# A change to a kernel

A Trainium2 kernel in raw Bass. Each change is traced through the code before it is run; then its result is given, and at the end why.

## The inputs

From the reference program:

~~~python
kernel_name = 'mk_adj_preln_d2_adj_r2_321b0d'
_drawn_inputs = setup_inputs
def setup_inputs(seed: int=0):
    np.random.seed(seed)
    _w = jnp.asarray
    def _rec_inputs():
        import jax
        import jax.numpy as jnp
        _gk = jax.random.key(seed)
        x = -0.0002928 + 1 * jax.random.normal(jax.random.fold_in(_gk, 1), (8, 1024, 128), jnp.float32)
        _a = jax.random.bernoulli(jax.random.fold_in(_gk, 2), 0.015625, (8, 1024, 1024))
        adj = _a.astype(jnp.int32)
        return (x, adj)
    x, adj = _rec_inputs()
    def _L0_gnn_setup():
        import jax, jax.numpy as jnp
        import numpy as np
        IN_F = 128
        OUT_F = 128
        ALPHA = 0.2
        def _xavier(key, shape, gain=1.414):
            fan_in, fan_out = (shape[0], shape[1])
            limit = gain * np.sqrt(6.0 / (fan_in + fan_out))
            return jax.random.uniform(key, shape, jnp.float32, -limit, limit)
        key = jax.random.key(seed)
        k1, k2, k3, k4 = jax.random.split(key, 4)
        B, N = (8, 1024)
        h = jax.random.normal(k1, (B, N, IN_F), jnp.float32)
        adj = jax.random.randint(k2, (B, N, N), 0, 2, jnp.int32)
        W = _xavier(k3, (IN_F, OUT_F))
        a = _xavier(k4, (2 * OUT_F, 1))
        return {'h': h, 'adj': adj, 'W': W, 'a': a}
    _L0_gnn_all = _L0_gnn_setup()
    _L0_gnn_in = {k: v for k, v in _L0_gnn_all.items() if k in ('W', 'a')}
    del _L0_gnn_all
    def _L1_gnn_setup():
        import jax, jax.numpy as jnp
        import numpy as np
        NEG_INF = -1000000000.0
        LEAKY_SLOPE = 0.2
        key = jax.random.key(seed)
        k1, k2, k3, k4 = jax.random.split(key, 4)
        B, N, D_in, D_out = (8, 1024, 128, 128)
        x = jax.random.normal(k1, (B, N, D_in), dtype=jnp.float32)
        adj_matrix = jax.random.randint(k2, (B, N, N), 0, 2, dtype=jnp.int32)
        W = jax.random.normal(k3, (D_out, D_in), dtype=jnp.float32) / np.sqrt(D_in)
        a = jax.random.normal(k4, (1, 2 * D_out), dtype=jnp.float32) / np.sqrt(2 * D_out)
        return {'x': x, 'adj_matrix': adj_matrix, 'W': W, 'a': a}
    _L1_gnn_all = _L1_gnn_setup()
    _L1_gnn_in = {k: v for k, v in _L1_gnn_all.items() if k in ('W', 'a')}
    del _L1_gnn_all
    return {'x': x, 'adj': adj, 'L0_gnn_W': _L0_gnn_in['W'], 'L0_gnn_a': _L0_gnn_in['a'], 'L1_gnn_W': _L1_gnn_in['W'], 'L1_gnn_a': _L1_gnn_in['a']}
def setup_inputs(seed=0):
    import zlib
    import numpy as np
    out = dict(_drawn_inputs(seed))
    spreads = {}
    factors = {}
    for name, (base, spread) in spreads.items():
        noise = np.random.default_rng([zlib.crc32(name.encode()), seed]).standard_normal(out[name].shape)
        drawn = base * np.exp(spread * noise) if base else spread * noise
        out[name] = jnp.asarray(drawn.astype(out[name].dtype))
    for name, factor in factors.items():
        out[name] = (out[name] * factor).astype(out[name].dtype)
    return out
~~~

## The kernel

This version passes the check below. Parts that the changes do not touch are left out, as marked.

~~~python
from contextlib import ExitStack
import concourse.bass as bass
from concourse import mybir
P = 128
F32 = mybir.dt.float32
I32 = mybir.dt.int32
ALU = mybir.AluOpType
ACT = mybir.ActivationFunctionType
AX_X = mybir.AxisListType.X
SLOPE = 0.2
EPS = 1e-5
EMPTY = 2.0 ** -112
Q_SCALE = 2.0 ** 80
def gat_two_layers(nc, x, adj, w0, w0t, a0, w1, w1t, a1, r_rows, out):
    B, T, _, N = adj.shape
    D = x.shape[2]
    C = D + 1
    E = D + 2
    BANK = 512
    NB = 3
    LAST = 2 * B - 1
# ... lines 22 to 29 stand in the diff
    xv = x.rearrange("b (p t) d -> b p (t d)", t=T)
    ov = out.rearrange("b (p t) d -> b p (t d)", t=T)
    with ExitStack() as ctx:
        def sb(name, shape, dt=F32):
            return ctx.enter_context(nc.sbuf_tensor(name, shape, dt))
        def ps(name, shape):
            return ctx.enter_context(nc.psum_tensor(name, shape, F32))
        def sem(name):
            return ctx.enter_context(nc.semaphore(name))
        ident = sb("ident", [P, P])
        neg_half = sb("neg_half", [P, T])
        gate = sb("gate", [P, 1])
        rT = sb("rT", [T, P])
        act_gate = sb("act_gate", [P, 1])
        w_ext = sb("w_ext", [P, 2, E])
        w_tr = sb("w_tr", [P, 2, D])
        a_cols = sb("a_cols", [P, 2, 2])
        adj_sb = sb("adj_sb", [P, SLOTS * T * N], I32)
        x0 = sb("x0", [P, SLOTS * T * D])
        x1 = sb("x1", [P, SLOTS * T * D])
        stats = sb("stats", [P, T, 6])
        mean2 = sb("mean2", [P, T])
        mdiff = sb("mdiff", [P, T])
        m2sum = sb("m2sum", [P, T])
        negmean = sb("negmean", [P, T])
        shift = sb("shift", [P, T])
# ... lines 56 to 61 stand in the diff
        wh = sb("wh", [P, 2, T, C])
        ecol = sb("ecol", [P, T, 2])
        emax = sb("emax", [P, 1])
        cmax = sb("cmax", [P, 1])
        zrow = sb("zrow", [P, T])
        args = sb("args", [P, 3, T])
        sqr = sb("sqr", [P, 2, 3, T])
        row_r = sb("row_r", [P, 2, N])
        uniform = sb("uniform", [P, 2, C])
        pbuf = sb("pbuf", [P, T, N])
        accs = sb("accs", [P, T, C])
        rec = sb("rec", [P, T])
        hp = sb("hp", [P, T, D])
        ex = sb("ex", [P, T * D])
# ... lines 76 to 86 stand in the diff
        adj_in = [sem(f"adj_in{t}") for t in range(T)]
        const_set = sem("const_set")
        wa_done = sem("wa_done")
        wext_ready = sem("wext_ready")
        bn_done = sem("bn_done")
        halves_done = sem("halves_done")
        mean_ready = sem("mean_ready")
        vareps_ready = sem("vareps_ready")
        rstd_ready = sem("rstd_ready")
        shift_ready = sem("shift_ready")
        xn_ready = sem("xn_ready")
        tr_done = sem("tr_done")
        hT_ready = sem("hT_ready")
        prj_done = sem("prj_done")
        e_copied = sem("e_copied")
        wh_ready = sem("wh_ready")
        emax_ready = sem("emax_ready")
# ... lines 104 to 108 left out
        q_ready = sem("q_ready")
        r_spread = sem("r_spread")
        row0_ready = sem("row0_ready")
# ... lines 112 to 115 left out
        p_ready = sem("p_ready")
# ... lines 117 to 125 left out
        x1_ready = sem("x1_ready")
        out_stored = sem("out_stored")
        def wait_x(eng, b):
            if isinstance(b, int) and b < SLOTS:
                if b == 0:
                    eng.wait_ge(x_half, 16)
                eng.wait_ge(x_first[b], 16)
# ... lines 133 to 139 stand in the diff
            return x_at(buf, b).rearrange("p (t d) -> p t d", t=T)
        def adj_at(b, t):
            return adj_sb[:, bass.ds((b % SLOTS) * (T * N) + t * N, N)]
        def schedule(eng, stage, setup, last):
            def pair(b):
                stage(2 * b + 3, 1, 1, b, (0, b + 2), 0, (1, b + 1))
                stage(2 * b + 4, 0, 0, b + 3, (1, b), 1, (0, b + 4))
# ... lines 147 to 159 left out
        def first(n):
            return isinstance(n, int) and n == 0
        def stage_of_layer1(b):
            return LAST - 1 if isinstance(b, int) and b == B - 2 else 2 * b + 3
        def norm_is_late(n):
            return isinstance(n, int) and n in NORM_LATE
        block = ctx.enter_context(nc.Block())
        @block.sync
        def _(sp):
            def load_adj(b, t):
                sp.dma_start(adj_at(b, t), adj[b, t]).then_inc(adj_in[t], 16)
            def later_x(b):
                sp.wait_ge(x1_ready, b - SLOTS + 1)
                if not isinstance(b, int) or b > SLOTS:
                    sp.wait_ge(x_in, 16 * (b - SLOTS))
                sp.dma_start(x_at(x0, b), xv[b]).then_inc(x_in, 16)
            def next_adj(b, tiles):
                for t in tiles:
                    sp.wait_ge(adj_in[t], 16 * b)
                    load_adj(b, t)
            def later_adj(b, tiles):
                for t in tiles:
                    sp.wait_ge(p_ready, T * (2 * b + 3) + t + 1)
                    load_adj(b + SLOTS, t)
            def write_r(m):
                sp.wait_ge(rT_ready, m)
                sp.dma_start(r_rows, rT[:, :]).then_inc(r_written, 16)
            def spread_row(m, g):
                sp.wait_ge(r_written, 16 * m)
                sp.dma_start(row_r[:, g, :],
                             r_rows.rearrange("t p -> (t p)").partition_broadcast(P)
                             ).then_inc(row_in, 16)
            def load_row(m, g):
                write_r(m)
                spread_row(m, g)
# ... lines 195 to 210 stand in the diff
            next_adj(1, [4])
            spread_row(1, 1)
            next_adj(1, range(5, T))
            next_adj(2, range(5))
            load_row(2, 0)
            next_adj(2, range(5, T))
            later_x(3)
# ... lines 218 to 228 left out
            with sp.Fori(0, B - 5) as b:
# ... lines 230 to 236 left out
            for k in range(NB):
                sp.wait_ge(last_ready, k + 1)
                lo, hi = k * NB * D, (k * NB + tiles_in[k]) * D
                sp.dma_start(ov[B - 1][:, lo:hi],
                             x_at(x1, B - 1)[:, lo:hi]).then_inc(out_stored, 16)
            sp.wait_ge(out_stored, 16 * (B - 1 + NB))
        @block.gpsimd
# ... lines 244 to 258 stand in the diff
                nc.gpsimd.affine_select(out=ident[:, :], in_=ident[:, :],
                                        compare_op=ALU.not_equal, fill=1.0, base=0,
                                        pattern=[[-1, P]], channel_multiplier=1).then_inc(const_set, 1)
# ... lines 262 to 286 stand in the diff
                                     accum_out=hsum[:, :]).then_inc(hT_ready, 1)
            def exps(m, g):
                act.wait_ge(args_ready, m + 1)
                nc.scalar.activation(sqr[:, g, :, :], args[:, :, :], ACT.Exp).then_inc(sqr_ready, 1)
# ... lines 291 to 306 stand in the diff
            def scale_accs(e):
                if not (isinstance(e, int) and e == 0):
                    act.wait_ge(hp_free, e)
                act.wait_ge(rec_ready, e + 1)
                for t in range(T):
                    op = nc.scalar.activation(hp[:, t, :], accs[:, t, 0:D], ACT.Copy,
                                              scale=rec[:, t:t + 1])
                op.then_inc(hp_ready, 1)
            def elu_exp(e, b):
                act.wait_ge(hp_ready, e + 1)
                nc.scalar.activation(ex[:, :], hp[:, :, :].rearrange("p t d -> p (t d)"),
                                     ACT.Exp).then_inc(ex_ready, 1)
                act.wait_ge(ex_ready, b + 1)
                nc.scalar.activation(ex[:, :], ex[:, :], ACT.Relu, bias=1.0,
# ... lines 321 to 342 stand in the diff
                        elu_exp(n - 1, epi[1])
# ... lines 344 to 385 stand in the diff
                dve.wait_ge(prj_done, m + 1)
                full = prj[:, 0:2, 0:NB * E].rearrange("p b (s e) -> p b s e", e=E)[:, :, :, D:E]
                nc.vector.tensor_copy(ecol[:, 0:2 * NB, :].rearrange("p (b s) e -> p b s e", b=2),
                                      full).then_inc(e_copied, 1)
                part = prj[:, 2, 0:tiles_in[2] * E].rearrange("p (s e) -> p s e", e=E)[:, :, D:E]
                nc.vector.tensor_copy(ecol[:, 2 * NB:T, :], part).then_inc(e_copied, 1)
                nc.vector.tensor_scalar(uniform[:, g, 0:D], USUM, EMPTY, None,
# ... lines 393 to 398 stand in the diff
                dve.wait_ge(cmax_ready, m + 1)
                nc.vector.tensor_scalar(zrow[:, :], ecol[:, :, 0], cmax[:, 0:1], 0.0, ALU.add,
                                        ALU.max).then_inc(z_ready, 1)
                nc.vector.tensor_scalar(args[:, 0, :], ecol[:, :, 1], cmax[:, 0:1], 1.0 - SLOPE,
                                        ALU.subtract, ALU.mult)
                nc.vector.tensor_scalar(args[:, 1, :], ecol[:, :, 1], cmax[:, 0:1], SLOPE,
                                        ALU.subtract, ALU.mult)
                dve.wait_ge(z_ready, m + 1)
                nc.vector.tensor_scalar(args[:, 2, :], zrow[:, :], SLOPE - 1.0, None,
                                        ALU.mult).then_inc(args_ready, 1)
            def mask(n, g, l, b, t):
                if l == 0:
# ... lines 411 to 424 stand in the diff
                if k == 0 and not (isinstance(e, int) and e == 0):
                    dve.wait_ge(hp_ready, e)
                dve.wait_ge(acc_done, NB * e + k + 1)
                w = tiles_in[k]
                nc.vector.tensor_tensor(
                    accs[:, k * NB:k * NB + w, :],
                    acc[:, k, 0:w * C].rearrange("p (s c) -> p s c", c=C),
                    uniform[:, g, :].unsqueeze(1).to_broadcast([P, w, C]),
                    ALU.add).then_inc(acc_copied, 1)
            def take_acc(e, g):
                for k in range(NB):
                    copy_acc(e, g, k)
                dve.wait_ge(acc_copied, NB * e + NB)
                nc.vector.reciprocal(rec[:, :], accs[:, :, D]).then_inc(rec_ready, 1)
            def add_hp(e, l, b):
                hp_row = hp[:, :, :].rearrange("p t d -> p (t d)")
                if l == 0:
                    dve.wait_ge(elu_ready, b + 1)
                    if not isinstance(b, int) or b >= SLOTS:
                        dve.wait_ge(out_stored, 16 * (b - SLOTS + 1))
                    nc.vector.scalar_tensor_tensor(x_at(x1, b), hp_row, 0.0, ex[:, :], ALU.max,
                                                   ALU.subtract).then_inc(hp_free, 1)
                else:
                    dve.wait_ge(hp_ready, e + 1)
                    nc.vector.tensor_tensor(x_at(x1, b), hp_row, x_at(x1, b),
                                            ALU.add).then_inc(hp_free, 1)
            def add_x0(e, l, b):
                if l == 0:
                    dve.wait_ge(hp_free, e + 1)
# ... lines 454 to 483 stand in the diff
                        mask(n, g, l, b, t)
                def residual(*parts):
                    if epi is not None:
                        for part in parts:
                            part(n - 1, *epi)
                def layernorm():
                    if norm is not None:
                        statistics(n + 2, *norm)
                        moments(n + 2)
                def prep_e():
                    if prep is not None:
                        copy_e(n + 1, 1 - g)
                def prep_args():
# ... lines 497 to 507 stand in the diff
                    take_acc(n - 1, 1 - g)
                    masks(2, 3, 4)
                    residual(add_hp)
                    masks(5, 6, 7)
                    return
                masks(*range(TAKE_AFTER + 1))
                take_acc(n - 1, 1 - g)
                prep_e()
                masks(4)
                prep_args()
                if norm_is_late(n):
                    residual(add_hp, add_x0)
                    layernorm()
                    masks(5, 6, 7)
                else:
                    layernorm()
                    masks(5)
                    residual(add_hp)
                    masks(6)
                    residual(add_x0)
                    masks(7)
            def last():
                x = x3_at(x1, B - 1)
                for k, w in enumerate(tiles_in):
                    lo = k * NB
                    copy_acc(LAST, 1, k)
                    dve.wait_ge(acc_copied, NB * LAST + k + 1)
                    nc.vector.reciprocal(rec[:, lo:lo + w], accs[:, lo:lo + w, D]).then_inc(rec_ready, 1)
                    dve.wait_ge(rec_ready, LAST + k + 1)
                    for t in range(lo, lo + w):
                        op = nc.vector.scalar_tensor_tensor(x[:, t, :], accs[:, t, 0:D],
                                                            rec[:, t:t + 1], x[:, t, :],
                                                            ALU.mult, ALU.add)
                    op.then_inc(last_ready, 1)
# ... lines 542 to 566 stand in the diff
                                     skip_group_check=True)
                nc.tensor.matmul(USUM, hsum[:, 0:1].to_broadcast([P, P]), w_ext[:, l, 0:D],
                                 start=False, stop=True, skip_group_check=True).then_inc(prj_done, 1)
            def spread_emax(m):
                pe.wait_ge(emax_ready, m + 1)
                nc.tensor.transpose(tp[:, 0:P], emax[:, 0:1].to_broadcast([P, P]),
                                    ident[:, :]).then_inc(emax_spread, 1)
            def spread_r(g):
                pe.wait_ge(sqr_ready, 1)
                for t in range(T):
                    mm = nc.tensor.transpose(tp[:, t * P:(t + 1) * P],
                                             sqr[:, g, 2, t:t + 1].to_broadcast([P, P]), ident[:, :])
                    if t % 4 == 3:
                        mm.then_inc(r_spread, 1)
            def turn_r(m, g):
                pe.wait_ge(sqr_ready, m + 1)
                nc.tensor.transpose(tp[0:T, 0:P], sqr[:, g, 2, :],
                                    ident[:, :]).then_inc(r_turned, 1)
            def keep_warm(count):
# ... lines 586 to 592 stand in the diff
                    pe.wait_ge(p_half, 1)
                else:
                    pe.wait_ge(p_ready, T * n + t + 1)
                for i, (k, s) in enumerate(bank_of):
                    if halved and i == T // 2:
                        pe.wait_ge(p_ready, 1)
                    if t == 0 and s == 0 and not (isinstance(n, int) and n == 0):
                        pe.wait_ge(acc_copied, NB * (n - 1) + k + 1)
                    mm = nc.tensor.matmul(acc[:, k, s * C:(s + 1) * C],
                                          pbuf[:, t, i * P:(i + 1) * P], wh[:, g, t, :],
                                          start=(t == 0 and s == 0), stop=(t == T - 1),
                                          skip_group_check=True)
                    if t == T - 1 and s == tiles_in[k] - 1:
                        mm.then_inc(acc_done, 1)
                if t == TAKE_AFTER:
                    mm.then_inc(p_used, 1)
            def attend_last(n, g):
                pe.wait_ge(wh_ready, T * n + T)
                for k, w in enumerate(tiles_in):
                    for t in range(LAST_SPLIT, T):
                        if k == 0:
                            pe.wait_ge(p_ready, T * n + t + 1)
                        for s in range(w):
                            i = k * NB + s
                            mm = nc.tensor.matmul(acc[:, k, s * C:(s + 1) * C],
                                                  pbuf[:, t, i * P:(i + 1) * P], wh[:, g, t, :],
                                                  start=False, stop=(t == T - 1),
                                                  skip_group_check=True)
                    mm.then_inc(acc_done, 1)
            def setup():
                pe.wait_ge(const_set, 4)
                keep_warm(WARM[0])
                pe.wait_ge(w_in, 96)
                for l in range(2):
                    mm = nc.tensor.matmul(prj[:, 0, 2 * l:2 * l + 2], w_tr[:, l, :], a_cols[:, l, :],
# ... lines 628 to 654 stand in the diff
                    tiles(*range(LAST_SPLIT))
                    attend_last(n, g)
                else:
                    project(n + 1, prep)
                    tiles(0)
                    spread_emax(n + 1)
                    tiles(1, 2)
                    turn_r(n + 1, 1 - g)
                    tiles(3, 4, 5, 6)
                    if norm is not None:
                        transposes(n + 2)
                    tiles(7)
            schedule(pe, stage, setup, lambda: None)
def kernel(x, adj, L0_gnn_W, L0_gnn_a, L1_gnn_W, L1_gnn_a):
# ... lines 669 to 675 left out
    w0, w1 = np.asarray(L0_gnn_W), np.asarray(L1_gnn_W)
    ins = {
        "x": x, "adj": adj,
        "w0": w0, "w0t": w0.T, "a0": np.asarray(L0_gnn_a).reshape(2, d).T,
        "w1": w1.T, "w1t": w1, "a1": np.asarray(L1_gnn_a).reshape(2, d).T,
# ... lines 681 to 693 left out
~~~

## The check

Each version is built for the chip and then run in the instruction-level simulator with its race detector on. The run must end, and the outputs must be finite and agree with the reference within bounds. A version can fail by a data race, a semaphore race, a deadlock, NaN or inf, wrong values, a read of memory that it has not written, or a refusal by the build. The simulator fills memory that was never written with NaN and refuses most reads of bytes that still belong to an earlier tile. The race detector takes semaphore waits and drains, with what follows from them, as order. Queue order serves between TensorE's matmuls and transposes, except in the row-tile case below; on another engine it does not order a compute instruction's write after an earlier compute instruction's read, whatever the distance. It also counts as data races, when nothing orders them, two engines on one PSUM bank and 32-partition quadrant, reads included; two matmuls from different row tiles of one tiling mode into one bank and quadrant; and two Pool instructions in which different Q7 cores both read or both write the same 16 partitions, the cores being counted from each operand's start partition. A wait on an engine's compute instruction covers its earlier compute instructions. Most reads of SBUF or PSUM bytes last written under another tensor's name are refused, padding included.

## Change 1, to the kernel above

~~~diff
--- before.py
+++ after.py
@@ -22,8 +22,8 @@
     SLOTS = 3
     TAKE_AFTER = 3
     LAST_SPLIT = T // 2
-    DVE_SHARE = 5
-    WARM = (24, 10, 8, 8, 10)
+    HALF = T // 2
+    WARM = (24, 6, 4, 3)
     NORM_LATE = (1, LAST - 2)
     bank_of = [(i // NB, i % NB) for i in range(T)]
     tiles_in = [NB, NB, T - 2 * NB]
@@ -56,6 +56,8 @@
         between = sb("between", [P, T])
         vareps = sb("vareps", [P, T])
         rstd = sb("rstd", [P, T])
+        rstd0 = sb("rstd0", [P, T])
+        q_rstd = sb("q_rstd", [P, T])
         xn = sb("xn", [P, T, D])
         hT = sb("hT", [P, T * P])
         hsum = sb("hsum", [P, 1])
@@ -76,11 +78,23 @@
         acc = ps("acc", [P, NB, BANK])
         prj = ps("prj", [P, NB, BANK])
         tp = ps("tp", [P, 2 * BANK])
+        HSUM0 = prj[:, NB - 1, tiles_in[-1] * E + D:tiles_in[-1] * E + D + 1]
         USUM = prj[:, NB - 1, tiles_in[-1] * E:tiles_in[-1] * E + D]
         w_in = sem("w_in")
         x_half = sem("x_half")
+        bn_half = sem("bn_half")
+        mean0_sum = sem("mean0_sum")
+        mean0_ready = sem("mean0_ready")
+        pool_halves = sem("pool_halves")
+        pool_means = sem("pool_means")
+        rstd0_ready = sem("rstd0_ready")
         xn_dve = sem("xn_dve")
-        row0_dve = sem("row0_dve")
+        tr_half = sem("tr_half")
+        hT_dve = sem("hT_dve")
+        hsum_done = sem("hsum_done")
+        hsum_ready = sem("hsum_ready")
+        usum_done = sem("usum_done")
+        q_rstd_ready = sem("q_rstd_ready")
         p_half = sem("p_half")
         x_first = [sem(f"x_first{b}") for b in range(SLOTS)]
         x_in = sem("x_in")
@@ -133,7 +147,7 @@
             else:
                 eng.wait_ge(x_in, 16 * (b - SLOTS + 1))
         def xn_before(m):
-            return T * m - DVE_SHARE
+            return T * m - HALF
         def x_at(buf, b):
             return buf[:, bass.ds((b % SLOTS) * (T * D), T * D)]
         def x3_at(buf, b):
@@ -195,16 +209,15 @@
             def store(b):
                 sp.wait_ge(hp_free, stage_of_layer1(b) + 1)
                 sp.dma_start(ov[b], x_at(x1, b)).then_inc(out_stored, 16)
-            half = T * D // 2
-            sp.dma_start(x0[:, 0:half], xv[0][:, 0:half]).then_inc(x_half, 16)
-            sp.dma_start(x0[:, half:2 * half], xv[0][:, half:2 * half]).then_inc(x_first[0], 16)
+            sp.dma_start(x0[:, 0:HALF * D], xv[0][:, 0:HALF * D]).then_inc(x_half, 16)
+            sp.dma_start(w_tr[:, 0, :], w0t).then_inc(w_in, 16)
+            sp.dma_start(a_cols[:, 0, :], a0).then_inc(w_in, 16)
+            sp.dma_start(w_ext[:, 0, 0:D], w0).then_inc(w_in, 16)
             sp.dma_start(x_at(x0, 1), xv[1]).then_inc(x_first[1], 16)
-            for l, (w, wt, a) in enumerate(((w0, w0t, a0), (w1, w1t, a1))):
-                sp.dma_start(w_tr[:, l, :], wt).then_inc(w_in, 16)
-                sp.dma_start(a_cols[:, l, :], a).then_inc(w_in, 16)
-                sp.dma_start(w_ext[:, l, 0:D], w).then_inc(w_in, 16)
+            for t in range(HALF):
+                load_adj(0, t)
             sp.dma_start(x_at(x0, 2), xv[2]).then_inc(x_first[2], 16)
-            for t in range(T):
+            for t in range(HALF, T):
                 load_adj(0, t)
             next_adj(1, range(4))
             write_r(1)
@@ -244,15 +257,36 @@
         def _(pool):
             def normaliser(m):
                 pool.wait_ge(vareps_ready, m + 1)
-                if not isinstance(m, int) or m > 0:
+                if not isinstance(m, int) or m > 1:
                     pool.wait_ge(xn_ready, xn_before(m))
-                if isinstance(m, int) and m == 1:
-                    pool.wait_ge(xn_dve, DVE_SHARE)
                 nc.gpsimd.tensor_tensor(rstd[:, :], vareps[:, :], neg_half[:, :],
                                         ALU.pow).then_inc(rstd_ready, 1)
-                pool.wait_ge(rstd_ready, m + 1)
+                pool.wait_ge(rstd_ready, m)
                 nc.gpsimd.tensor_tensor(shift[:, :], negmean[:, :], rstd[:, :],
                                         ALU.mult).then_inc(shift_ready, 1)
+            def variance(m):
+                pool.wait_ge(bn_done, m + 1)
+                nc.gpsimd.tensor_tensor(mdiff[:, :], stats[:, :, 1], stats[:, :, 4],
+                                        ALU.subtract).then_inc(pool_halves, 1)
+                nc.gpsimd.tensor_tensor(m2sum[:, :], stats[:, :, 2], stats[:, :, 5],
+                                        ALU.add).then_inc(pool_halves, 1)
+                pool.wait_ge(pool_halves, 3 * m + 2)
+                nc.gpsimd.tensor_tensor(between[:, :], mdiff[:, :], mdiff[:, :],
+                                        ALU.mult).then_inc(pool_means, 1)
+                nc.gpsimd.tensor_scalar(m2sum[:, :], m2sum[:, :], D * EPS, 1.0 / D, ALU.add,
+                                        ALU.mult).then_inc(pool_means, 1)
+                pool.wait_ge(pool_means, 4 * m + 2)
+                nc.gpsimd.tensor_scalar(between[:, :], between[:, :], 0.25, None,
+                                        ALU.mult).then_inc(pool_means, 1)
+                pool.wait_ge(pool_means, 4 * m + 3)
+                nc.gpsimd.tensor_tensor(vareps[:, :], m2sum[:, :], between[:, :],
+                                        ALU.add).then_inc(vareps_ready, 1)
+            def centre(m):
+                nc.gpsimd.tensor_tensor(mean2[:, :], stats[:, :, 1], stats[:, :, 4],
+                                        ALU.add).then_inc(pool_halves, 1)
+                pool.wait_ge(pool_halves, 3 * m)
+                nc.gpsimd.tensor_scalar(negmean[:, :], mean2[:, :], -0.5, None,
+                                        ALU.mult).then_inc(pool_means, 1)
             def setup():
                 nc.gpsimd.memset(ident[:, :], 0.0).then_inc(const_set, 1)
                 pool.wait_ge(const_set, 1)
@@ -262,25 +296,45 @@
                 nc.gpsimd.memset(neg_half[:, :], -0.5).then_inc(const_set, 1)
                 nc.gpsimd.memset(uniform[:, :, D:C], EMPTY * N).then_inc(const_set, 1)
                 pool.wait_ge(const_set, 4)
-                normaliser(0)
+                variance(0)
+                pool.wait_ge(vareps_ready, 1)
+                nc.gpsimd.tensor_tensor(rstd0[:, :], vareps[:, :], neg_half[:, :],
+                                        ALU.pow).then_inc(rstd0_ready, 1)
+                pool.wait_ge(rstd0_ready, 1)
+                pool.wait_ge(xn_ready, HALF)
+                pool.wait_ge(xn_dve, HALF)
+                pool.wait_ge(bn_done, 2)
+                centre(1)
+                variance(1)
                 normaliser(1)
-                normaliser(2)
             def stage(n, g, l, b, epi, prep, norm):
-                if norm is not None and not first(n):
+                if norm is not None:
                     normaliser(n + 2)
             schedule(pool, stage, setup, lambda: None)
         @block.scalar
         def _(act):
             def normalise(m, l, b):
-                if not isinstance(m, int) or m > 0:
-                    act.wait_ge(tr_done, m)
-                act.wait_ge(shift_ready, m + 1)
+                act.wait_ge(tr_done, m)
+                act.wait_ge(shift_ready, m)
                 nc.scalar.activation(act_gate[:, :], shift[:, 0:1], ACT.Copy)
                 src = x3_at(x1 if l else x0, b)
-                for t in range(DVE_SHARE if isinstance(m, int) and m == 0 else 0, T):
+                for t in range(T):
                     nc.scalar.activation(xn[:, t, :], src[:, t, :], ACT.Identity,
                                          bias=shift[:, t:t + 1],
                                          scale=rstd[:, t:t + 1]).then_inc(xn_ready, 1)
+            def centre_first():
+                act.wait_ge(mean0_ready, 1)
+                src = x3_at(x0, 0)
+                for t in range(HALF):
+                    nc.scalar.activation(xn[:, t, :], src[:, t, :], ACT.Relu,
+                                         bias=negmean[:, t:t + 1]).then_inc(xn_ready, 1)
+            def copy_hT_first():
+                act.wait_ge(tr_half, 1)
+                nc.scalar.activation(hT[:, 0:HALF * P], tp[:, 0:HALF * P],
+                                     ACT.Copy).then_inc(hT_ready, 1)
+            def copy_hsum_first():
+                act.wait_ge(hsum_done, 1)
+                nc.scalar.activation(hsum[:, :], HSUM0, ACT.Copy).then_inc(hsum_ready, 1)
             def copy_hT(m):
                 act.wait_ge(tr_done, m + 1)
                 nc.scalar.activation(hT[:, :], tp[:, :], ACT.Relu,
@@ -291,16 +345,23 @@
                 act.wait_ge(sqr_ready, m + 1)
                 nc.scalar.mul(wh[:, g, :, D], sqr[:, g, 1, :], Q_SCALE).then_inc(q_ready, 1)
             def scale_wh(m, g, tiles):
-                act.wait_ge(q_ready, m + 1)
+                first_batch = isinstance(m, int) and m == 0
+                if first_batch:
+                    act.wait_ge(q_rstd_ready, 1)
+                else:
+                    act.wait_ge(q_ready, m + 1)
                 for t in tiles:
                     k, s = bank_of[t]
+                    scale = q_rstd[:, t:t + 1] if first_batch else wh[:, g, t, D:C]
                     nc.scalar.activation(wh[:, g, t, 0:D], prj[:, k, s * E:s * E + D], ACT.Copy,
-                                         scale=wh[:, g, t, D:C]).then_inc(wh_ready, 1)
+                                         scale=scale).then_inc(wh_ready, 1)
             def copy_r(m, g):
                 if isinstance(m, int) and m == 0:
-                    act.wait_ge(r_spread, 1)
-                    nc.scalar.activation(row_r[:, g, 0:N // 2], tp[:, 0:N // 2],
-                                         ACT.Copy).then_inc(row0_ready, 1)
+                    for k in range(2):
+                        act.wait_ge(r_spread, k + 1)
+                        half = slice(k * N // 2, (k + 1) * N // 2)
+                        nc.scalar.activation(row_r[:, g, half], tp[:, half],
+                                             ACT.Copy).then_inc(row0_ready, 1)
                 else:
                     act.wait_ge(r_turned, m)
                     nc.scalar.activation(rT[:, :], tp[0:T, 0:P], ACT.Copy).then_inc(rT_ready, 1)
@@ -321,22 +382,34 @@
                                      scale=-1.0).then_inc(elu_ready, 1)
             def rows(m, g):
                 exps(m, g)
-                if isinstance(m, int) and m == 0:
-                    scale_wh(m, g, range(2))
-                    copy_r(m, g)
-                    scale_wh(m, g, range(2, T))
-                else:
-                    scale_wh(m, g, range(4))
-                    copy_r(m, g)
-                    scale_wh(m, g, range(4, T))
+                scale_wh(m, g, range(4))
+                copy_r(m, g)
+                scale_wh(m, g, range(4, T))
             def setup():
-                normalise(0, 0, 0)
-                copy_hT(0)
+                half = slice(HALF * D, T * D)
+                nc.scalar.dma_start(x0[:, half], xv[0][:, half]).then_inc(x_first[0], 16)
+                nc.scalar.dma_start(w_tr[:, 1, :], w1t).then_inc(w_in, 16)
+                nc.scalar.dma_start(a_cols[:, 1, :], a1).then_inc(w_in, 16)
+                nc.scalar.dma_start(w_ext[:, 1, 0:D], w1).then_inc(w_in, 16)
+                centre_first()
+                copy_hT_first()
+                exps(0, 0)
+                copy_hsum_first()
+                scale_wh(0, 0, range(1))
+                copy_r(0, 0)
+                scale_wh(0, 0, range(1, 3))
                 normalise(1, 0, 1)
-                rows(0, 0)
+                scale_wh(0, 0, range(3, T - 1))
                 copy_hT(1)
-                normalise(2, 0, 2)
+                scale_wh(0, 0, range(T - 1, T))
             def stage(n, g, l, b, epi, prep, norm):
+                if first(n):
+                    exps(1, 1 - g)
+                    copy_r(1, 1 - g)
+                    normalise(2, *norm)
+                    scale_wh(1, 1 - g, range(T))
+                    copy_hT(2)
+                    return
                 if epi is not None:
                     scale_accs(n - 1)
                     if epi[0] == 0:
@@ -344,42 +417,63 @@
                 if prep is not None:
                     rows(n + 1, 1 - g)
                 if norm is not None:
-                    if not first(n):
-                        normalise(n + 2, *norm)
+                    normalise(n + 2, *norm)
                     copy_hT(n + 2)
             schedule(act, stage, setup, lambda: None)
         @block.vector
         def _(dve):
+            def means_first(lo, hi, k):
+                dve.wait_ge(bn_half, 1) if k == 0 else dve.wait_ge(bn_done, 1)
+                nc.vector.tensor_tensor(mean2[:, lo:hi], stats[:, lo:hi, 1], stats[:, lo:hi, 4],
+                                        ALU.add).then_inc(mean0_sum, 1)
+                dve.wait_ge(mean0_sum, k + 1)
+                nc.vector.tensor_scalar(negmean[:, lo:hi], mean2[:, lo:hi], -0.5, None,
+                                        ALU.mult).then_inc(mean0_ready, 1)
+            def statistics_first():
+                src = x3_at(x0, 0)
+                dve.wait_ge(x_half, 16)
+                nc.vector.memset(gate[:, :], 0.0)
+                for t in range(HALF):
+                    st = nc.vector.bn_stats(stats[:, t, :], src[:, t, :])
+                st.then_inc(bn_half, 1)
+                means_first(0, HALF, 0)
+                dve.wait_ge(x_first[0], 16)
+                nc.vector.memset(gate[:, :], 0.0)
+                for t in range(HALF, T):
+                    st = nc.vector.bn_stats(stats[:, t, :], src[:, t, :])
+                st.then_inc(bn_done, 1)
+                means_first(HALF, T, 1)
+                dve.wait_ge(mean0_ready, 2)
+                for t in range(HALF, T):
+                    nc.vector.tensor_scalar(xn[:, t, :], src[:, t, :], negmean[:, t:t + 1], 0.0,
+                                            ALU.add, ALU.max).then_inc(xn_dve, 1)
             def statistics(m, l, b):
                 if l:
                     dve.wait_ge(x1_ready, b + 1)
-                elif isinstance(b, int) and b == 0:
-                    dve.wait_ge(x_half, 16)
                 else:
                     wait_x(dve, b)
+                if isinstance(m, int) and m <= 2:
+                    dve.wait_ge(vareps_ready, m)
                 nc.vector.memset(gate[:, :], 0.0)
                 src = x3_at(x1 if l else x0, b)
                 for t in range(T):
-                    if l == 0 and isinstance(b, int) and b == 0 and t == T // 2:
-                        dve.wait_ge(x_first[0], 16)
                     st = nc.vector.bn_stats(stats[:, t, :], src[:, t, :])
                 st.then_inc(bn_done, 1)
             def moments(m):
                 dve.wait_ge(bn_done, m + 1)
-                if not isinstance(m, int) or m > 0:
-                    dve.wait_ge(shift_ready, m)
+                dve.wait_ge(shift_ready, m - 1)
                 nc.vector.tensor_tensor(mdiff[:, :], stats[:, :, 1], stats[:, :, 4],
                                         ALU.subtract).then_inc(halves_done, 1)
                 nc.vector.scalar_tensor_tensor(m2sum[:, :], stats[:, :, 2], D * EPS, stats[:, :, 5],
                                                ALU.add, ALU.add).then_inc(halves_done, 1)
                 nc.vector.tensor_tensor(mean2[:, :], stats[:, :, 1], stats[:, :, 4],
                                         ALU.add).then_inc(halves_done, 1)
-                dve.wait_ge(halves_done, 3 * m + 3)
+                dve.wait_ge(halves_done, 3 * m - 3)
                 nc.vector.scalar_tensor_tensor(between[:, :], mdiff[:, :], 0.25, mdiff[:, :],
                                                ALU.mult, ALU.mult).then_inc(mean_ready, 1)
                 nc.vector.tensor_scalar(negmean[:, :], mean2[:, :], -0.5, None,
                                         ALU.mult).then_inc(mean_ready, 1)
-                dve.wait_ge(mean_ready, 2 * m + 2)
+                dve.wait_ge(mean_ready, 2 * m - 2)
                 nc.vector.scalar_tensor_tensor(vareps[:, :], m2sum[:, :], 1.0 / D, between[:, :],
                                                ALU.mult, ALU.add).then_inc(vareps_ready, 1)
             def copy_e(m, g):
@@ -393,6 +487,23 @@
                                         ALU.mult).then_inc(e_copied, 1)
                 dve.wait_ge(e_copied, 3 * m + 3)
                 nc.vector.tensor_reduce(emax[:, :], ecol[:, :, 1], AX_X, ALU.max).then_inc(emax_ready, 1)
+            def copy_e_first():
+                dve.wait_ge(prj_done, 1)
+                dve.wait_ge(rstd0_ready, 1)
+                for lo, hi, k0, k1 in ((0, 2 * NB, 0, 2), (2 * NB, T, 2, NB)):
+                    w = (hi - lo) // (k1 - k0)
+                    raw = prj[:, k0:k1, 0:w * E].rearrange("p b (s e) -> p b s e", e=E)[:, :, :, D:E]
+                    by = rstd0[:, lo:hi].rearrange("p (b s) -> p b s", b=k1 - k0)
+                    nc.vector.tensor_tensor(
+                        ecol[:, lo:hi, :].rearrange("p (b s) e -> p b s e", b=k1 - k0), raw,
+                        by.unsqueeze(3).to_broadcast([P, k1 - k0, w, 2]),
+                        ALU.mult).then_inc(e_copied, 1)
+                dve.wait_ge(e_copied, 2)
+                nc.vector.tensor_reduce(emax[:, :], ecol[:, :, 1], AX_X, ALU.max).then_inc(emax_ready, 1)
+            def uniform_first():
+                dve.wait_ge(usum_done, 1)
+                nc.vector.tensor_scalar(uniform[:, 0, 0:D], USUM, EMPTY, None,
+                                        ALU.mult).then_inc(e_copied, 1)
             def exp_args(m):
                 dve.wait_ge(emax_spread, m + 1)
                 nc.vector.tensor_reduce(cmax[:, :], tp[:, 0:P], AX_X, ALU.max).then_inc(cmax_ready, 1)
@@ -411,14 +522,16 @@
                     dve.wait_ge(adj_in[t], 16 * (b + 1))
                 if not first(n) and t == 0:
                     dve.wait_ge(p_used, n)
-                if t == 0:
+                if first(n):
+                    dve.wait_ge(row0_ready, 2)
+                elif t == 0:
                     dve.wait_ge(row_in, 16 * n)
                 nc.vector.scalar_tensor_tensor(pbuf[:, t, :], row_r[:, g, :],
                                                sqr[:, g, 0, t:t + 1], adj_at(b, t),
                                                ALU.max, ALU.min).then_inc(p_ready, 1)
             def mask_part(g, b, t, cols):
                 dve.wait_ge(adj_in[t], 16)
-                return nc.vector.scalar_tensor_tensor(pbuf[:, t, cols], row_r[:, g, cols],
+                return nc.vector.scalar_tensor_tensor(pbuf[:, t, cols], tp[:, cols],
                                                       sqr[:, g, 0, t:t + 1],
                                                       adj_at(b, t)[:, cols], ALU.max, ALU.min)
             def copy_acc(e, g, k):
@@ -454,30 +567,25 @@
                     nc.vector.tensor_tensor(x_at(x1, b), x_at(x1, b), x_at(x0, b),
                                             ALU.add).then_inc(x1_ready, 1)
             def setup():
-                statistics(0, 0, 0)
-                moments(0)
-                statistics(1, 0, 1)
+                statistics_first()
                 dve.wait_ge(wa_done, 1)
                 nc.vector.tensor_copy(w_ext[:, :, D:E],
                                       prj[:, 0, 0:4].rearrange("p (l e) -> p l e", l=2)
                                       ).then_inc(wext_ready, 1)
-                dve.wait_ge(shift_ready, 1)
-                for t in range(DVE_SHARE):
-                    nc.vector.tensor_scalar(xn[:, t, :], x3_at(x0, 0)[:, t, :], rstd[:, t:t + 1],
-                                            shift[:, t:t + 1], ALU.mult,
-                                            ALU.add).then_inc(xn_dve, 1)
-                moments(1)
-                statistics(2, 0, 2)
-                moments(2)
-                copy_e(0, 0)
+                dve.wait_ge(tr_done, 1)
+                nc.vector.tensor_copy(hT[:, HALF * P:T * P],
+                                      tp[:, HALF * P:T * P]).then_inc(hT_dve, 1)
+                statistics(1, 0, 1)
+                copy_e_first()
                 exp_args(0)
+                dve.wait_ge(q_ready, 1)
+                nc.vector.tensor_tensor(q_rstd[:, :], wh[:, 0, :, D], rstd0[:, :],
+                                        ALU.mult).then_inc(q_rstd_ready, 1)
+                dve.wait_ge(r_spread, 1)
+                mask_part(0, 0, 0, slice(0, N // 2)).then_inc(p_half, 1)
                 dve.wait_ge(r_spread, 2)
-                nc.vector.tensor_copy(row_r[:, 0, N // 2:N],
-                                      tp[:, N // 2:N]).then_inc(row0_dve, 1)
-                dve.wait_ge(row0_ready, 1)
-                mask_part(0, 0, 0, slice(0, N // 2)).then_inc(p_half, 1)
-                dve.wait_ge(row0_dve, 1)
                 mask_part(0, 0, 0, slice(N // 2, N)).then_inc(p_ready, 1)
+                uniform_first()
             def stage(n, g, l, b, epi, prep, norm):
                 def masks(*tiles):
                     for t in tiles:
@@ -497,11 +605,13 @@
                     if prep is not None:
                         exp_args(n + 1)
                 if first(n):
-                    masks(1, 2)
+                    masks(1, 2, 3)
+                    layernorm()
+                    masks(4)
                     prep_e()
-                    masks(3)
+                    masks(5)
                     prep_args()
-                    masks(4, 5, 6, 7)
+                    masks(6, 7)
                     return
                 if isinstance(n, int) and n == LAST:
                     masks(0, 1)
@@ -542,25 +652,55 @@
             schedule(dve, stage, setup, last)
         @block.tensor
         def _(pe):
+            def turn(t):
+                return nc.tensor.transpose(tp[:, t * P:(t + 1) * P], xn[:, t, :], ident[:, :])
+            def transposes_first():
+                for t in range(HALF):
+                    pe.wait_ge(xn_ready, t + 1)
+                    mm = turn(t)
+                mm.then_inc(tr_half, 1)
+                keep_warm(WARM[2])
+                for t in range(HALF, T):
+                    pe.wait_ge(xn_dve, t - HALF + 1)
+                    mm = turn(t)
+                mm.then_inc(tr_done, 1)
             def transposes(m):
                 if isinstance(m, int) and m == 1:
-                    pe.wait_ge(row0_dve, 1)
-                    pe.wait_ge(row0_ready, 1)
-                elif not isinstance(m, int) or m > 1:
+                    pe.wait_ge(p_ready, 1)
+                    pe.wait_ge(row0_ready, 2)
+                else:
                     pe.wait_ge(rT_ready, m - 1)
-                if not (isinstance(m, int) and m == 0):
-                    pe.wait_ge(xn_ready, xn_before(m + 1))
-                for t in [*range(DVE_SHARE, T), *range(DVE_SHARE)]:
-                    if isinstance(m, int) and m == 0 and t < DVE_SHARE:
-                        pe.wait_ge(xn_dve, t + 1)
-                    elif isinstance(m, int) and m == 0:
-                        pe.wait_ge(xn_ready, t - DVE_SHARE + 1)
-                    mm = nc.tensor.transpose(tp[:, t * P:(t + 1) * P], xn[:, t, :], ident[:, :])
+                pe.wait_ge(xn_ready, xn_before(m + 1))
+                for t in range(T):
+                    mm = turn(t)
                 mm.then_inc(tr_done, 1)
+            def project_first():
+                pe.wait_ge(wext_ready, 1)
+                pe.wait_ge(hT_ready, 1)
+                for t, (k, s) in enumerate(bank_of):
+                    if t == HALF:
+                        pe.wait_ge(hT_dve, 1)
+                    mm = nc.tensor.matmul(prj[:, k, s * E:(s + 1) * E], hT[:, t * P:(t + 1) * P],
+                                          w_ext[:, 0, :], start=(s == 0), stop=True,
+                                          skip_group_check=True)
+                mm.then_inc(prj_done, 1)
+            def hsum_first(tiles):
+                pe.wait_ge(rstd0_ready, 1)
+                for t in tiles:
+                    mm = nc.tensor.matmul(HSUM0, xn[:, t, :], rstd0[:, t:t + 1], start=False,
+                                          stop=True, skip_group_check=True)
+                if tiles[-1] == T - 1:
+                    mm.then_inc(hsum_done, 1)
+            def usum_first():
+                pe.wait_ge(hsum_ready, 1)
+                nc.tensor.matmul(USUM, hsum[:, 0:1].to_broadcast([P, P]), w_ext[:, 0, 0:D],
+                                 start=False, stop=True,
+                                 skip_group_check=True).then_inc(usum_done, 1)
             def project(m, l):
                 pe.wait_ge(hT_ready, m + 1)
-                if not isinstance(m, int) or m > 0:
-                    pe.wait_ge(wh_ready, T * m)
+                pe.wait_ge(wh_ready, T * m)
+                if isinstance(m, int) and m == 1:
+                    pe.wait_ge(e_copied, 3)
                 for t, (k, s) in enumerate(bank_of):
                     nc.tensor.matmul(prj[:, k, s * E:(s + 1) * E], hT[:, t * P:(t + 1) * P],
                                      w_ext[:, l, :], start=(s == 0), stop=True,
@@ -586,7 +726,9 @@
                 for _ in range(count):
                     nc.tensor.transpose(acc[:, 0, 0:P], ident[:, :], ident[:, :])
             def attend(n, g, t):
-                if t % 4 == 0:
+                if first(n):
+                    pe.wait_ge(wh_ready, t + 1)
+                elif t % 4 == 0:
                     pe.wait_ge(wh_ready, T * n + t + 4)
                 halved = first(n) and t == 0
                 if halved:
@@ -628,27 +770,28 @@
                                           start=(l == 0), stop=True, skip_group_check=True)
                 mm.then_inc(wa_done, 1)
                 keep_warm(WARM[1])
-                transposes(0)
-                keep_warm(WARM[2])
-                pe.wait_ge(wext_ready, 1)
-                project(0, 0)
+                transposes_first()
+                project_first()
+                hsum_first(range(HALF))
+                spread_emax(0)
+                hsum_first(range(HALF, T))
                 keep_warm(WARM[3])
-                spread_emax(0)
-                keep_warm(WARM[4])
                 spread_r(0)
-                transposes(1)
+                usum_first()
             def stage(n, g, l, b, epi, prep, norm):
                 def tiles(*ts):
                     for t in ts:
                         attend(n, g, t)
                 if first(n):
-                    tiles(0)
+                    tiles(0, 1)
+                    transposes(1)
+                    tiles(2)
                     project(1, prep)
-                    tiles(1)
+                    tiles(3)
                     spread_emax(1)
-                    tiles(2)
+                    tiles(4)
                     turn_r(1, 1)
-                    tiles(3, 4, 5, 6)
+                    tiles(5, 6)
                     transposes(2)
                     tiles(7)
                 elif isinstance(n, int) and n == LAST:
~~~

### Trace

1. Hunks in order.
- Constants: `HALF` = 4 replaces `DVE_SHARE`; `WARM` has 4 entries.
- New SBUF `rstd0`, `q_rstd`; `HSUM0` = `prj` bank 2, column 2·130+128 = 388; new semaphores.
- `xn_before(m)` = 8m−4.
- SP loads: second half of x0 and layer-1 weights move to the ACT queue.
- Pool: `variance`, `centre`, `rstd0`; `rstd_ready` and `shift_ready` count one lower.
- ACT: `centre_first`, `copy_hT_first` (`tp` bank 0), `copy_hsum_first` (`prj` bank 2), `scale_wh` by `q_rstd`, `copy_r` reads both `tp` halves, new setup and stage 0.
- DVE: `statistics_first`, `copy_e_first`, `uniform_first`, `mask_part` reads `tp`, `hT` second half, `moments` counts.
- PE: `transposes_first`, `project_first`, `hsum_first`, `usum_first`, new `attend` wait, stage 0 order.

2. PSUM layout. `tp` is [P, 1024] fp32: columns 0–511 are one bank, 512–1023 the next. `prj` bank k holds tiles by `bank_of`: tiles 0–2 in bank 0, 3–5 in bank 1, 6–7 in bank 2 at columns 0–259. `USUM` is 260–387 and `HSUM0` is 388, both in bank 2. The Trainium skill, PSUM — Partial Sum Buffer, states that two engines on one bank and quadrant collide, read against read included, even on disjoint columns.

3. Statistics and variance of batch 0. Pool `variance(0)` waits `bn_done` ≥ 1, the last `bn_stats`, which covers all of `stats`. `pool_halves` reaches 2 (wait 2), `pool_means` 2 then 3 (waits 2, 3), `vareps_ready` 1. Does `statistics(1)` overwrite `stats` under Pool's reads? It waits `vareps_ready` ≥ 1, a later Pool instruction. DVE's own reads of `stats` are closed by `dve.wait_ge(mean0_ready, 2)`.

4. `centre(1)` writes `mean2` and `negmean`. It follows `pool.wait_ge(xn_ready, HALF)` and `pool.wait_ge(xn_dve, HALF)`, which cover ACT's and DVE's reads of `negmean`. Counts: `pool_halves` 3 (wait 3·1 = 3), `pool_means` 4; `variance(1)` brings `pool_halves` to 5 (wait 5) and `pool_means` to 6, 7 (waits 6, 7). `normaliser(1)` waits `vareps_ready` ≥ 2, raises `rstd_ready` to 1 and waits 1. `negmean` is covered by the `pool_means` wait at 6. The numbers agree.

5. `tp` in the first transposes. PE writes tiles 0–3 to bank 0, raises `tr_half`; ACT reads bank 0 while PE writes tiles 4–7 to bank 1. `keep_warm` writes `acc` bank 0. DVE reads bank 1 after `tr_done` ≥ 1. Different banks throughout. `spread_emax(0)` rewrites bank 0 after `project_first` waited `hT_ready` ≥ 1, so ACT's read is done.

6. `hsum_first(range(HALF))` writes `HSUM0` in `prj` bank 2. PE order: `project_first` (last matmul raises `prj_done` to 1), then `pe.wait_ge(rstd0_ready, 1)`, then four matmuls into bank 2. DVE `copy_e_first`: `dve.wait_ge(prj_done, 1)`, `dve.wait_ge(rstd0_ready, 1)`, then for (lo, hi, k0, k1) = (6, 8, 2, 3), w = 2, it reads `prj[:, 2:3, 0:260]` columns 128–129 and 258–259 on all 128 partitions.

7. Does anything order those PE writes against that DVE read? DVE's waits before it, after those of `statistics_first`: `wa_done`, `tr_done` 1, `x_first[1]`, `vareps_ready` 1, `prj_done` 1, `rstd0_ready` 1. The latest PE instruction any of them covers is the last `project_first` matmul; the `HSUM0` matmuls come after it. In the other direction, PE's waits before those matmuls, after those of `transposes_first`, are `wext_ready`, `hT_ready`, `hT_dve`, `rstd0_ready`. `hT_dve` comes from the DVE copy that precedes `statistics(1)` and `copy_e_first`. `rstd0_ready` comes from Pool, which at that point has waited on `bn_done` ≥ 1 only. The first PE wait that covers `copy_e_first` is `emax_ready` in `spread_emax(0)`, after the four matmuls. TensorE writes and VectorE reads bank 2, all four quadrants, with no order: a bank conflict by the check's rule, independent of timing.

8. Values of `HSUM0`. The matmul for tile 6 has `start=(s == 0)` and clears the bits of bank 2; column 388 is not written by `project_first`, so the first `start=False` matmul overwrites and the other seven add. No never-written PSUM value is added. `xn` holds relu(x − mean); times `rstd0` > 0 it equals relu of the normalised value, which the old `Relu` copy gave. `hsum_first(range(HALF, T))` follows the `emax_ready` wait and is clear of DVE's read.

9. `tp` after `spread_r(0)`. `r_spread` rises at t = 3 (bank 0 full) and t = 7 (bank 1 full). ACT `copy_r(0, 0)`: wait `r_spread` ≥ 1, read `tp[:, 0:512]`; wait ≥ 2, read `tp[:, 512:1024]`. DVE: `dve.wait_ge(r_spread, 1)`, `mask_part` reads `tp[:, 0:512]`; wait ≥ 2, reads `tp[:, 512:1024]`. The old `row0_ready` wait before the first `mask_part` is removed. DVE's last wait on ACT is `q_ready` ≥ 1, from `exps`, before `copy_r`. ACT's last wait on DVE is `q_rstd_ready`, before `mask_part`. Both engines read bank 0, then bank 1, unordered. This is a second conflict.

10. `prj` bank 2 later. `copy_hsum_first` waits `hsum_done`, after all eight matmuls; `usum_first` waits `hsum_ready`. DVE `uniform_first` reads `USUM` after `usum_done`. ACT `scale_wh(0, 0, range(3, T - 1))` reads tile 6 in bank 2 after `normalise(1)`, whose wait `tr_done` ≥ 1 was met long before; `shift_ready` ≥ 1 covers DVE only to `bn_done` 2. Nothing orders this read after `usum_first` or `uniform_first`: a third conflict, later in time.

11. Deadlock in setup? ACT `exps(0)` needs `args_ready`, from `exp_args(0)` after `spread_emax(0)`, which needs only `copy_e_first`. `hsum_done` follows directly on PE. `wh_ready` is 1, 3, then 7 after `normalise(1)`. PE stage 0: `attend` 0 and 1 need `wh_ready` 1, 2; `transposes(1)` needs `xn_ready` ≥ 12 = 4+8, given by `normalise(1)`; `attend` 2 needs 3. `project(1)` needs `hT_ready` 2 and `wh_ready` 8, both after `copy_hT(1)`, which needs `tr_done` 2. The chain advances.

12. `moments(2)` waits `shift_ready` 1, `halves_done` 3, `mean_ready` 2, which match a first DVE use. `w_in` totals six DMAs, 96, awaited whole. The lines of `schedule` are left out.

13. Weighing. Steps 7, 9 and 10 each show two engines on one PSUM bank and quadrant with no semaphore path between them. Step 7 is met first, in setup, on every schedule, before any output is formed. Counts, first reads and the wait chain hold, so no deadlock or NaN is expected earlier. The forecast is a data race: TensorE's `HSUM0` matmuls against VectorE's read in `copy_e_first`, on `prj` bank 2.

Verdict before the run: it fails with a data race (chance of passing: 3 in 100).

### Result

The version failed with a data race.

~~~text
PsumBankConflict: PSUM bank conflict (core 0): DVE READ(prj) and the earlier PE WRITE(prj) both use PSUM bank 5, partitions 0-31, and nothing orders them: the earlier instruction is PE instruction #56 and engine DVE is only synchronized with PE instructions through #52.
Prior Instruction I-2208 :  PE Matmult out=[dt.float32@prj_set+1412:[[1536, 128], [1, 1]]] in=[dt.float32@rstd0_set+3:[[8, 128], [1, 1]], dt.float32@xn_set+384:[[1024, 128], [1, 128]]] start_tensor_calc=False stop_tensor_calc=True tile_size=(128, 128) tile_position=(0, 0) 
Current Instruction I-1138 : DVE TensorTensor out=[dt.float32@ecol_set+12:[[16, 128], [1, 4]]] in=[dt.float32@prj_set+1152:[[1536, 128], [130, 2], [1, 2]], dt.float32@rstd0_set+6:[[8, 128], [1, 2], [0, 2]]] op=AluOpType.mult  update:S[e_copied]++1
~~~

## Trying a fix

Step 7 found this: PE #56 writes `HSUM0` from `xn` tile 3, DVE reads `prj+1152` in `copy_e_first`, and DVE covers PE only through #52. Order bank 2 behind `emax_ready`; order steps 9 and 10 with `p_half`, `p_ready` and `e_copied`, keeping the direct `tp` masks.

~~~diff
--- before.py
+++ after.py
@@ -360,4 +360,5 @@
                     for k in range(2):
                         act.wait_ge(r_spread, k + 1)
+                        act.wait_ge(p_ready if k else p_half, 1)
                         half = slice(k * N // 2, (k + 1) * N // 2)
                         nc.scalar.activation(row_r[:, g, half], tp[:, half],
@@ -400,5 +401,7 @@
                 scale_wh(0, 0, range(1, 3))
                 normalise(1, 0, 1)
-                scale_wh(0, 0, range(3, T - 1))
+                scale_wh(0, 0, range(3, 2 * NB))
+                act.wait_ge(e_copied, 3)
+                scale_wh(0, 0, range(2 * NB, T - 1))
                 copy_hT(1)
                 scale_wh(0, 0, range(T - 1, T))
@@ -773,7 +776,6 @@
                 transposes_first()
                 project_first()
-                hsum_first(range(HALF))
                 spread_emax(0)
-                hsum_first(range(HALF, T))
+                hsum_first(range(T))
                 keep_warm(WARM[3])
                 spread_r(0)
~~~

All `HSUM0` matmuls now follow `emax_ready`; ACT reads each `tp` bank after DVE's mask of it, and tile 6 after `uniform_first`. DVE reaches `p_half`, `p_ready` 1 and `e_copied` 3 using only earlier ACT work, so no cycle appears. The next `p_ready` increment follows `row0_ready` 2, and the next `e_copied` increment follows `wh_ready` 8. A further fault in the rewritten setup or left-out lines is the remaining risk. Chance of passing: 83 in 100.

The patched version passed the check.

The pass confirms the reordered bank 2 traffic with the waits for steps 9 and 10; the patched version was not run on a chip. The patch cures the fault. It gives up the overlap of four `HSUM0` matmuls with `copy_e_first`, and of each ACT row copy with DVE's mask of the same half of `tp`. `pe.wait_ge(e_copied, 2)` before those matmuls was another place, which no run tried. No run tested the `copy_r` or `scale_wh` hunk alone.

## Why change 1 failed

The check and the Trainium skill, "PSUM — Partial Sum Buffer", give the rule: two engines on one bank and quadrant, with nothing to order them, can collide even on disjoint columns. Before the change, `prj_done` rode on the `USUM` matmul, the last write into that bank before `copy_e` read it. A run on the chip would be harmed when the two overlap: that page says an error is raised and colliding reads mostly return wrong data.

The trace in hindsight. Step 7 decided it and named the reported pair of accesses.

The failing run stopped before the conflicts of steps 9 and 10, so no run reported them. The patched version orders both: ACT reads each half of `tp` only after `p_half` or `p_ready`, and `scale_wh` takes tiles 6 and 7 only after `e_copied` ≥ 3. Steps 1 and 2 took T = 8 from the indices used.

To carry over. When two engines access one PSUM bank and 32-partition quadrant, reads included, check that waits order the two accesses one way or the other; disjoint columns give no protection.
